# Neighbour-max graph layer, then masked graph attention, over eight batches

A Trainium2 kernel in raw Bass, and a series of changes to it. Each change is traced through the code, then its result is given.

Each batch has sixteen 128-row tiles, and the kernel walks one tile per step. Layer 0 normalises `x` into an HBM table, finds the first 25 neighbours of each node from the adjacency signs, gathers their rows and takes a maximum, while layer 1 runs masked attention for the batch before. The sync engine issues plain DMAs on one queue with its steps unrolled in Python; gpsimd issues the gathers; ACT, DVE and PE run the step bodies in device loops cut by `SECTIONS`, so a body's flags come from the `t` it was traced with. The next batch's row pairs go through `xn[0]` and `xn[1]` into `table[1 - tb]`. Many buffers are double, and all order between engines comes from cumulative semaphore counts such as `xn_in`, `hn_ready`, `hn_stored`, `adj_in` and `signed`.

## The inputs

The reference program's inputs, by name, type and shape:

~~~text
x: float32 [8, 2048, 256]
adj: int32 [8, 2048, 2048]
L0_gnn_W: float32 [512, 256]
L0_gnn_b: float32 [256]
L1_gnn_W: float32 [256, 256]
L1_gnn_a: float32 [512, 1]
~~~

## The kernel

This version passes the check below.

~~~python
from contextlib import ExitStack
import concourse.bass as bass
from concourse import mybir
fp32 = mybir.dt.float32
bf16 = mybir.dt.bfloat16
i32 = mybir.dt.int32
u8 = mybir.dt.uint8
ALU = mybir.AluOpType
ACT = mybir.ActivationFunctionType
AX = mybir.AxisListType
P = 128
NB, N, C = 8, 2048, 256
TILES = N // P
HALF = N // 2
KEEP = 25
ROWS = N + 1
WORD = 8
WORDS = N // WORD
CHUNKS = (9, 8, 8)
PAIRS = TILES // 2
EPS = 1e-5
SLOPE = 0.4
BLOCKED = 1e30
C_ID, C_PACK, C_KEY, C_IOTA = 0, P, P + 16, P + 16 + WORDS
C_COLS = C_IOTA + WORD
class Order:
    def __init__(self, sem):
        self.sem, self.n = sem, 0
    def mark(self, instruction):
        instruction.then_inc(self.sem, 1)
        self.n += 1
        return self.n
def graph_layers(nc, x, adj, W0, b0, W1, a1, const_f, const_i, out):
    ctx = ExitStack()
    with ctx:
        def sb(name, shape, dt):
            return ctx.enter_context(nc.sbuf_tensor(name, shape, dt))
        def ps(name, shape, dt):
            return ctx.enter_context(nc.psum_tensor(name, shape, dt))
        def sem(name):
            return ctx.enter_context(nc.semaphore(name))
        table = [nc.dram_tensor(f"h_table{u}", (ROWS, C), fp32).ap() for u in range(2)]
        edges_t = nc.dram_tensor("edges_t", (NB * N, N), u8).ap()
        x1_dram = nc.dram_tensor("x1_rows", (NB * N, C), fp32).ap()
        x_rows = x.rearrange("b n c -> (b n) c")
        adj_rows = adj.rearrange("b n m -> (b n) m")
        out_rows = out.rearrange("b n c -> (b n) c")
        cf = sb("cf", [P, C_COLS], fp32)
        cb = sb("cb", [P, P + 16], bf16)
        ci = sb("ci", [P, WORD], i32)
        ident, identb, pack = cf[:, C_ID:C_ID + P], cb[:, 0:P], cb[:, P:P + 16]
        w0 = sb("w0", [P, 4, C], fp32)
        w1 = sb("w1", [P, 2, C + 1], fp32)
        wa1 = sb("wa1", [P, 2, P], fp32)
        bias0 = sb("bias0", [1, C], fp32)
        ones = sb("ones", [1, P], fp32)
        zeros = sb("zeros", [1, 512], bf16)
        zrow = sb("zrow", [1, C], fp32)
        xn = [sb(f"xn{u}", [P, 2, C], fp32) for u in range(2)]
        bn6 = sb("bn6", [P, 3, 6], fp32)
        mv = [sb(f"mv{u}", [P, 3, 2], fp32) for u in range(2)]
        std = [sb(f"std{u}", [P, 3], fp32) for u in range(2)]
        rs = [sb(f"rs{u}", [P, 3], fp32) for u in range(2)]
        nmr = [sb(f"nmr{u}", [P, 3], fp32) for u in range(2)]
        lt = sb("lt", [P, 2, 3], fp32)
        ad = [sb(f"ad{u}", [P, N], i32) for u in range(2)]
        sg = sb("sg", [P, N], bf16)
        bits = sg[:, :].rearrange("p (m n) -> p m n", n=P)
        stage = sb("stage", [P, TILES, 8 * P], u8)
        wv = sb("wv", [P, WORDS], fp32)
        wt = sb("wt", [P, WORDS], fp32)
        top = sb("top", [P, 32], fp32)
        topi = sb("topi", [P, KEEP], i32)
        hi = sb("hi", [P, KEEP], i32)
        bt = sb("bt", [P, KEEP, WORD], i32)
        cand = sb("cand", [P, KEEP, WORD], fp32)
        cand2 = sb("cand2", [P, KEEP, WORD], fp32)
        top2 = sb("top2", [P, 32], fp32)
        idx = [sb(f"idx{u}", [P, KEEP], i32) for u in range(2)]
        gb = [sb(f"gb{c}", [P, n + (c > 0), C], fp32) for c, n in enumerate(CHUNKS)]
        xl = [sb(f"xl{u}", [P, C], fp32) for u in range(2)]
        hl = [sb(f"hl{u}", [P, 2, C], fp32) for u in range(2)]
        hcat = sb("hcat", [P, 4, P], fp32)
        x1 = [sb(f"x1_{u}", [P, C], fp32) for u in range(2)]
        y1 = sb("y1", [P, C], fp32)
        h1t = sb("h1t", [P, 2, P], fp32)
        h_acc = sb("h_acc", [P, TILES, C + 1], fp32)
        s1_acc = sb("s1_acc", [P, N], fp32)
        h_all = sb("h_all", [P, TILES, C + 1], fp32)
        s1_all = sb("s1_all", [P, N], fp32)
        s2p = sb("s2p", [P, TILES], fp32)
        s2n = sb("s2n", [P, TILES], fp32)
        edge = [sb(f"edge{u}", [P, 2, N], u8) for u in range(2)]
        nbt = sb("nbt", [P, N], bf16)
        val = [sb(f"val{u}", [P, N], fp32) for u in range(2)]
        lk = sb("lk", [P, N], fp32)
        ex = [sb(f"ex{u}", [P, HALF], fp32) for u in range(2)]
        hz = [sb(f"hz{u}", [P, C], fp32) for u in range(2)]
        m_t = sb("m_t", [P, 3], fp32)
        nb = sb("nb", [P, TILES], fp32)
        za = [sb(f"za{u}", [P, 2], fp32) for u in range(2)]
        zs = sb("zs", [P, 1], fp32)
        rz = sb("rz", [P, TILES], fp32)
        xo = sb("xo", [P, 8, C], fp32)
        go = sb("go", [P, 8, C], fp32)
        ps_av = ps("ps_av", [P, 8 * C], fp32)
        ps_c = ps("ps_c", [P, 1024], fp32)
        ps_t = ps("ps_t", [P, 512], fp32)
        ps_l = ps("ps_l", [P, 512], fp32)
        sgt = ps_c[:, :].bitcast(bf16)
        words = ps_c[:, 0:WORDS]
        S = {n: sem(n) for n in (
            "consts_in", "weights_ready", "ones_ready", "zrow_stored",
            "signed", "signs_transposed", "bits_ready", "edges_ready", "edges_stored", "words_done", "words_read",
            "idx_ready", "stats_ready", "std_ready", "norm_ready", "hn_ready",
            "agg_ready", "cat_transposed", "cat_ready", "out0_done", "y1_ready", "y1_transposed", "h1t_ready",
            "h_done", "h_saved", "h_copied", "s1_copied",
            "blocked_ready", "val_ready", "relu_ready", "leaky_ready", "exp_ready", "hz_ready", "av_done",
            "sweep_done", "gelu_done", "xo_in", "res_ready", "out_stored", "order",
            "sp_passed", "pool_passed", "dve_passed")}
        adj_in = [sem(f"adj_in{u}") for u in range(2)]
        xn_in = [sem(f"xn_in{u}") for u in range(2)]
        hn_stored = [sem(f"hn_stored{u}") for u in range(2)]
        l_in = [sem(f"l_in{u}") for u in range(2)]
        x1_stored = [sem(f"x1_stored{u}") for u in range(2)]
        edge_in = [sem(f"edge_in{u}") for u in range(2)]
        gathered = [sem(f"gathered{c}") for c in range(3)]
        maxed = [sem(f"maxed{c}") for c in range(3)]
        def lk_of(jj, drain):
            return gb[0][:, 0:8, :].rearrange("p k c -> p (k c)") if drain and jj else lk
        SECTIONS = {False: [(0, 0, 1), (2, 1, 4), (8, 4, 5), (10, 5, 7), (14, 7, 8)],
                    True: [(0, 0, 1), (2, 1, 4), (8, 4, 5), (10, 5, 6), (12, 6, 7), (14, 7, 8)]}
        def wait_apart(engine, name, semaphore, value):
            engine.wait_ge(semaphore, value)
            engine.sem_inc(S[name], 1)
        block = ctx.enter_context(nc.Block())
        @block.sync
        def _(sp):
            def load_adj(a, u):
                sp.dma_start(ad[u][:, :], adj_rows[bass.ds(a * P, P), :]).then_inc(adj_in[u], 16)
            def load_xn(m, u):
                sp.dma_start(xn[u][:, :, :], x_rows[bass.ds(m * 2 * P, 2 * P), :].rearrange("(k p) c -> p k c", p=P)
                             ).then_inc(xn_in[u], 16)
            def store_hn(tb, k, m, u):
                wait_apart(sp, "sp_passed", S["hn_ready"], m + 1)
                sp.dma_start(table[tb][k * 2 * P:(k + 1) * 2 * P, :].rearrange("(k p) c -> p k c", p=P),
                             xn[u][:, :, :]).then_inc(hn_stored[u], 16)
            def load_l(tb, b, t, u):
                sp.dma_start(xl[u][:, :], x_rows[bass.ds(b * N + t * P, P), :]).then_inc(l_in[u], 16)
                sp.dma_start(hl[u][:, 0, :], table[tb][t * P:(t + 1) * P, :]).then_inc(l_in[u], 16)
            def load_edge(bt_, t, u):
                sp.dma_start(edge[u][:, :, :], edges_t[bass.ds(bt_ * N + (t % 8) * 2 * P, 2 * P), :]
                             .rearrange("(k p) n -> p k n", p=P)).then_inc(edge_in[u], 16)
            sp.dma_start(cf[:, :], const_f).then_inc(S["consts_in"], 16)
            load_xn(0, 0)
            load_xn(1, 1)
            load_adj(0, 0)
            load_adj(1, 1)
            sp.dma_start(ci[:, :], const_i).then_inc(S["consts_in"], 16)
            sp.dma_start(w0[:, :, :], W0.rearrange("(k p) o -> p k o", p=P)).then_inc(S["consts_in"], 16)
            sp.dma_start(w1[:, :, 0:C], W1.rearrange("(k p) o -> p k o", p=P)).then_inc(S["consts_in"], 16)
            sp.dma_start(bias0[:, :], b0.rearrange("(a o) -> a o", a=1)).then_inc(S["consts_in"], 16)
            sp.dma_start(val[0][:, 0:2 * C], a1.rearrange("f a -> a f").partition_broadcast(P)
                         if False else a1.rearrange("f a -> a f").to_broadcast([P, 2 * C])).then_inc(S["consts_in"], 16)
            sp.sem_inc(S["edges_stored"], 16)
            for m in range(PAIRS):
                store_hn(0, m, m, m % 2)
                if m + 2 < PAIRS:
                    wait_apart(sp, "sp_passed", hn_stored[m % 2], 16 * (m // 2 + 1))
                    load_xn(m + 2, m % 2)
                if m % 2:
                    a = m // 2
                    wait_apart(sp, "sp_passed", S["signed"], a + 1)
                    load_adj(2 + a, a % 2)
            wait_apart(sp, "sp_passed", S["ones_ready"], 1)
            for tb in range(2):
                sp.dma_start(table[tb][N:ROWS, :], zrow[:, :]).then_inc(S["zrow_stored"], 16)
            for u in range(2):
                wait_apart(sp, "sp_passed", hn_stored[u], 16 * PAIRS // 2)
            load_l(0, 0, 0, 0)
            def store_edges(b, q):
                g4 = b * 4 + q
                wait_apart(sp, "sp_passed", S["edges_ready"], g4 * 4 + 4)
                wait_apart(sp, "sp_passed", S["edges_stored"], g4 * 16 + 16)
                at = 4 * P * (q % 2)
                sp.dma_start(edges_t.rearrange("(b m p) n -> b p m n", p=P, m=TILES)[bass.ds(b, 1)]
                             .rearrange("b p m n -> p (b m) n")[:, :, q * 4 * P:(q + 1) * 4 * P],
                             stage[:, :, at:at + 4 * P]).then_inc(S["edges_stored"], 16)
            store_edges(0, 0)
            def step(b, tb, t, n, a, l, e, w, last):
                v = b * TILES + t
                u = t % 2
                if n:
                    m = (b + 1) * PAIRS + t
                    wait_apart(sp, "sp_passed", hn_stored[u], (b + 1) * 64 + t // 2 * 16)
                    load_xn(m, u)
                if e:
                    nt = (t + 1) % 16
                    eb = b - 1 + (t + 1) // 16
                    if t == 15:
                        wait_apart(sp, "sp_passed", S["edges_stored"], 16 * 4 * eb + 16 * 5)
                    if w:
                        wait_apart(sp, "sp_passed", S["blocked_ready"], (b - 1) * 32 + 2 * t)
                    load_edge(eb, nt, nt % 2)
                if l and not (type(b) is int and b == NB - 1 and t == 15):
                    wait_apart(sp, "sp_passed", S["cat_transposed"], v)
                    wait_apart(sp, "sp_passed", S["stats_ready"], PAIRS + v)
                    if t == 15:
                        for k in range(2):
                            wait_apart(sp, "sp_passed", hn_stored[k], b * 64 + 128)
                        load_l(1 - tb, b + 1, 0, 0)
                    else:
                        load_l(tb, b, t + 1, (t + 1) % 2)
                if a:
                    wait_apart(sp, "sp_passed", S["signed"], v + 5)
                    load_adj(v + 6, u)
                if l:
                    wait_apart(sp, "sp_passed", S["stats_ready"], PAIRS + v + 1)
                    sp.dma_start(x1_dram[bass.ds(v * P, P), :], x1[u][:, :]).then_inc(x1_stored[u], 16)
                if n:
                    if t == 0:
                        wait_apart(sp, "sp_passed", maxed[2], b * TILES + 1)
                        wait_apart(sp, "sp_passed", S["cat_transposed"], b * TILES)
                    store_hn(1 - tb, t, m, u)
                if t % 4 == 3 and l and not (last and t == 15):
                    store_edges(b + (t + 1) // 16, (t + 1) // 4 % 4)
            def load_xo(bt_, h, f):
                wait_apart(sp, "sp_passed", S["res_ready"], f)
                for u in range(2):
                    wait_apart(sp, "sp_passed", x1_stored[u], bt_ * 128 + 128)
                sp.dma_start(xo[:, :, :], x1_dram[bass.ds(bt_ * N + h * HALF, HALF), :]
                             .rearrange("(k p) c -> p k c", p=P)).then_inc(S["xo_in"], 16)
            def store_out(bt_, h, f):
                wait_apart(sp, "sp_passed", S["res_ready"], f + 1)
                sp.dma_start(out_rows[bass.ds(bt_ * N + h * HALF, HALF), :].rearrange("(k p) c -> p k c", p=P),
                             go[:, :, :]).then_inc(S["out_stored"], 16)
            def round_(b, tb, first=False, last=False, drain=False):
                for t in range(TILES):
                    step(b, tb, t, n=t < 8 and not last and not drain, a=not drain and not (last and t >= 10),
                         l=not drain, e=(not first or t == 15) and not (drain and t == 15), w=not first and not (type(b) is int and b == 1 and t == 0), last=last)
                    if not first:
                        if t == 3:
                            if not (type(b) is int and b == 1):
                                store_out(b - 2, 1, b * 2 - 3)
                            load_xo(b - 1, 0, b * 2 - 2)
                        if t == 11:
                            store_out(b - 1, 0, b * 2 - 2)
                            load_xo(b - 1, 1, b * 2 - 1)
            round_(0, 0, first=True)
            round_(1, 1)
            with sp.Fori(2, NB - 2, 2) as b:
                round_(b, 0)
                round_(b + 1, 1)
            round_(NB - 2, 0)
            round_(NB - 1, 1, last=True)
            round_(NB, 0, drain=True)
            store_out(NB - 1, 1, 2 * NB - 1)
            wait_apart(sp, "sp_passed", S["out_stored"], 16 * 2 * NB)
        @block.gpsimd
        def _(pool):
            nc.gpsimd.memset(zeros[:, :], 0.0).then_inc(S["ones_ready"], 2)
            pool.wait_ge(S["zrow_stored"], 32)
            with pool.Fori(0, NB, 2) as b2:
                for tb in range(2):
                    b = b2 + tb
                    for u in range(2):
                        wait_apart(pool, "pool_passed", hn_stored[u], b * 64 + 64)
                    with pool.Fori(0, PAIRS) as i:
                        for u in range(2):
                            g = b * TILES + i * 2 + u
                            wait_apart(pool, "pool_passed", S["idx_ready"], g + 1)
                            k = 0
                            for c, n in enumerate(CHUNKS):
                                wait_apart(pool, "pool_passed", maxed[c], g + 1)
                                for s in range(n):
                                    pool.indirect_dma_start(gb[c][:, s + (c > 0), :], None, table[tb],
                                                            bass.IndirectOffsetOnAxis(idx[u][:, k:k + 1], 0)
                                                            ).then_inc(gathered[c], 16)
                                    k += 1
        @block.scalar
        def _(act):
            def sign(k, a, u):
                act.wait_ge(adj_in[u], k * 16 + 16)
                act.wait_ge(S["words_done"], a)
                nc.scalar.activation(sg[:, :], ad[u][:, :], ACT.Sign).then_inc(S["signed"], 1)
            def evacuate_signs(a, col):
                act.wait_ge(S["signs_transposed"], a + 1)
                nc.scalar.activation(bits, sgt.rearrange("p (m n) -> p m n", n=P), ACT.Square).then_inc(S["bits_ready"], 1)
                act.wait_ge(S["edges_stored"], a // 4 * 16)
                nc.scalar.activation(stage[:, :, bass.ds(col, P)], sgt.rearrange("p (m n) -> p m n", n=P), ACT.Relu
                                     ).then_inc(S["edges_ready"], 1)
            def root(q, u, cols):
                act.wait_ge(S["stats_ready"], q + 1)
                nc.scalar.activation(std[u][:, cols], mv[u][:, cols, 1], ACT.Sqrt, bias=EPS).then_inc(S["std_ready"], 1)
            def norm_pair(q, m, u):
                act.wait_ge(S["norm_ready"], q + 1)
                for k in range(2):
                    ins = nc.scalar.activation(xn[u][:, k, :], xn[u][:, k, :], ACT.Relu,
                                               bias=nmr[u][:, k:k + 1], scale=rs[u][:, k:k + 1])
                ins.then_inc(S["hn_ready"], 1)
            act.wait_ge(S["consts_in"], 16 * 6)
            for m in range(PAIRS):
                u = m % 2
                act.wait_ge(xn_in[u], 16 * (m // 2 + 1))
                root(m, u, slice(0, 2))
                norm_pair(m, m, u)
                if m % 2:
                    sign(m // 4, m // 2, m // 2 % 2)
                    evacuate_signs(m // 2, m // 2 * P)
            def blocked(i, k, jj, u, cols):
                act.wait_ge(edge_in[u], k * 16 + 16)
                act.wait_ge(S["val_ready"], i)
                nc.scalar.activation(nbt[:, cols], edge[u][:, jj, cols], ACT.Identity, scale=BLOCKED, bias=-BLOCKED
                                     ).then_inc(S["blocked_ready"], 1)
            def relu_part(i, j, jj, sweep, drain):
                w = HALF if sweep else N
                act.wait_ge(S["val_ready"], i + 1)
                act.wait_ge(S["exp_ready"], i - drain)
                nc.scalar.activation(lk_of(jj, drain)[:, 0:w], val[jj][:, 0:w], ACT.Relu, scale=1 - SLOPE,
                                     bias=s2p[:, bass.ds(j, 1)]).then_inc(S["relu_ready"], 1)
            def exp_part(i, j, jj, sweep, drain):
                act.wait_ge(S["leaky_ready"], i + 1)
                act.wait_ge(S["av_done"], i)
                bias, q = nb[:, bass.ds(j, 1)], lk_of(jj, drain)
                if sweep == 0:
                    nc.scalar.activation(ex[jj][:, :], q[:, 0:HALF], ACT.Exp, bias=bias, accum_out=za[jj][:, 0:1])
                    nc.scalar.activation(q[:, HALF:N], q[:, HALF:N], ACT.Exp, bias=bias, accum_out=za[jj][:, 1:2]
                                         ).then_inc(S["exp_ready"], 1)
                else:
                    nc.scalar.activation(ex[jj][:, :], q[:, 0:HALF], ACT.Exp, bias=bias).then_inc(S["exp_ready"], 1)
            def flush(f):
                act.wait_ge(S["sweep_done"], f + 1)
                act.wait_ge(S["out_stored"], f * 16)
                nc.scalar.activation(go[:, :, :], ps_av[:, :].rearrange("p (k c) -> p k c", c=C), ACT.Gelu
                                     ).then_inc(S["gelu_done"], 1)
            def step(b, i, u, t, n, a, l, new, old, fl, drain):
                v = b * TILES + i * 2 + u
                k = b * PAIRS + i
                it = (b - 1) * 32 + i * 4 + u * 2
                sweep, before = t // 8 % 2, (t - 1) // 8 % 2
                j = i * 4 + u * 2 - 16 * sweep
                j1 = j - 1 if t % 8 else 15
                j2 = j - 2 if t % 8 else 14
                cols = slice(HALF, N) if sweep else slice(0, N)
                if new:
                    blocked(it, k - PAIRS, 0, u, cols)
                if fl is not None:
                    flush(fl)
                if old:
                    exp_part(it - 2, j2, 0, before, drain)
                if l:
                    act.wait_ge(S["cat_transposed"], v + 1)
                    nc.scalar.copy(hcat[:, :, :], ps_t[:, :].rearrange("p (k n) -> p k n", n=P)).then_inc(S["cat_ready"], 1)
                if old:
                    relu_part(it - 1, j1, 1, before, drain)
                if a:
                    sign(k + 2, v + 4, u)
                if new:
                    blocked(it + 1, k - PAIRS, 1, u, cols)
                if l:
                    root(PAIRS + v, u, slice(0 if n else 2, 3))
                if a:
                    evacuate_signs(v + 4, (v + 4) % 8 * P)
                if l:
                    act.wait_ge(S["y1_transposed"], v + 1)
                    nc.scalar.activation(h1t[:, :, :], ps_t[:, 0:C].rearrange("p (k n) -> p k n", n=P), ACT.Relu
                                         ).then_inc(S["h1t_ready"], 1)
                if old:
                    exp_part(it - 1, j1, 1, before, drain)
                if t == 0 and new:
                    act.wait_ge(S["h_saved"], b * TILES)
                    act.wait_ge(S["hz_ready"], (b - 1) * 32)
                    nc.scalar.copy(h_all[:, :, :], h_acc[:, :, :]).then_inc(S["h_copied"], 1)
                if l:
                    act.wait_ge(S["h_done"], v + 1)
                    if not (type(b) is int and b == 0):
                        act.wait_ge(S["s1_copied"], b)
                        act.wait_ge(S["h_copied"], b)
                    nc.scalar.copy(h_acc[:, bass.ds(i * 2 + u, 1), :].rearrange("p a c -> p (a c)"), ps_l[:, 0:C + 1])
                    nc.scalar.copy(s1_acc[:, bass.ds((i * 2 + u) * P, P)], ps_l[:, 384:384 + P]).then_inc(S["h_saved"], 1)
                if new:
                    relu_part(it, j, 0, sweep, drain)
                if n:
                    norm_pair(PAIRS + v, (b + 1) * PAIRS + i * 2 + u, u)
            def round_(b, first=False, last=False, drain=False):
                def pair(i, t0):
                    for u in range(2):
                        t = t0 + u
                        one = type(b) is int and b == 1
                        fl = {1: b * 2 - 3, 9: b * 2 - 2}.get(t) if not first and not (one and t == 1) else None
                        step(b, i, u, t, n=t < 8 and not last and not drain, a=not drain and not (last and t >= 12),
                             l=not drain, new=not first, old=not first and not (one and t == 0), fl=fl, drain=drain)
                for t0, i0, end in SECTIONS[last]:
                    if end == i0 + 1:
                        pair(i0, t0)
                    else:
                        with act.Fori(i0, end) as i:
                            pair(i, t0)
            round_(0, first=True)
            round_(1)
            with act.Fori(2, NB - 1) as b:
                round_(b)
            round_(NB - 1, last=True)
            round_(NB, drain=True)
            step(NB + 1, 0, 0, 0, n=False, a=False, l=False, new=False, old=True, fl=None, drain=True)
            flush(2 * NB - 1)
        @block.vector
        def _(dve):
            order = S["order"]
            V = nc.vector
            def end_order(o):
                dve.wait_ge(order, o.n)
                dve.sem_clear(order)
            def statistics(o, src, slot, u, ready=None):
                n = o.mark(V.bn_stats(bn6[:, slot, :], src))
                dve.wait_ge(order, n)
                ins = V.bn_aggr(mv[u][:, slot, :], bn6[:, slot, :])
                if ready is not None:
                    ins.then_inc(ready, 1)
                else:
                    o.mark(ins)
            def normaliser(o, q, u, cols):
                mean, var = mv[u][:, cols, 0], mv[u][:, cols, 1]
                dve.wait_ge(S["std_ready"], q + 1)
                dve.wait_ge(order, o.n)
                n = o.mark(V.reciprocal(rs[u][:, cols], std[u][:, cols]))
                dve.wait_ge(order, n)
                n = o.mark(V.tensor_tensor(lt[:, 0, cols], rs[u][:, cols], rs[u][:, cols], ALU.mult))
                dve.wait_ge(order, n)
                n = o.mark(V.scalar_tensor_tensor(out=lt[:, 1, cols], in0=var, scalar=EPS, in1=lt[:, 0, cols],
                                                  op0=ALU.add, op1=ALU.mult))
                dve.wait_ge(order, n)
                n = o.mark(V.tensor_scalar(lt[:, 0, cols], lt[:, 1, cols], -0.5, 1.5, ALU.mult, ALU.add))
                dve.wait_ge(order, n)
                n = o.mark(V.tensor_tensor(rs[u][:, cols], rs[u][:, cols], lt[:, 0, cols], ALU.mult))
                dve.wait_ge(order, n)
                V.scalar_tensor_tensor(out=nmr[u][:, cols], in0=mean, scalar=-1.0, in1=rs[u][:, cols],
                                       op0=ALU.mult, op1=ALU.mult).then_inc(S["norm_ready"], 1)
            def read_words(o, a):
                dve.wait_ge(S["words_done"], a + 1)
                n = o.mark(V.scalar_tensor_tensor(out=wt[:, :], in0=words, scalar=0.0, in1=cf[:, C_KEY:C_KEY + WORDS],
                                                  op0=ALU.is_gt, op1=ALU.mult))
                dve.wait_ge(order, n)
                V.tensor_tensor(wv[:, :], wt[:, :], words, ALU.add).then_inc(S["words_read"], 1)
            def search(o, a, u, find_words, find_nodes):
                nodes = cand[:, :, :].rearrange("p k w -> p (k w)")
                work = cand2[:, :, :].rearrange("p k w -> p (k w)")
                nw = nn = o.n
                if find_words:
                    wait_apart(dve, "dve_passed", S["words_read"], a + 1)
                if find_nodes:
                    dve.wait_ge(order, nn)
                    nn = o.mark(V.tensor_tensor(cand2[:, :, :], hi[:, :].unsqueeze(2).to_broadcast([P, KEEP, WORD]),
                                                cf[:, C_IOTA:C_IOTA + WORD].unsqueeze(1).to_broadcast([P, KEEP, WORD]),
                                                ALU.subtract))
                if find_words:
                    dve.wait_ge(order, nw)
                    nw = o.mark(V.max(top[:, 0:8], wv[:, :]))
                if find_nodes:
                    dve.wait_ge(order, nn)
                    nn = o.mark(V.scalar_tensor_tensor(out=cand[:, :, :], in0=bt[:, :, :], scalar=0.0,
                                                       in1=cand2[:, :, :], op0=ALU.is_gt, op1=ALU.mult))
                if find_words:
                    dve.wait_ge(order, nw)
                    nw = o.mark(V.match_replace(wt[:, :], top[:, 0:8], wv[:, :], 0.0))
                if find_nodes:
                    dve.wait_ge(order, nn)
                    nn = o.mark(V.max(top2[:, 0:8], nodes))
                for r in range(1, 4):
                    if find_words:
                        dve.wait_ge(order, nw)
                        nw = o.mark(V.max(top[:, 8 * r:8 * r + 8], wt[:, :]))
                    if find_nodes:
                        dve.wait_ge(order, nn)
                        nn = o.mark(V.match_replace(work, top2[:, 8 * r - 8:8 * r], nodes if r == 1 else work, 0.0))
                    if find_words and r < 3:
                        dve.wait_ge(order, nw)
                        nw = o.mark(V.match_replace(wt[:, :], top[:, 8 * r:8 * r + 8], wt[:, :], 0.0))
                    if find_words and r == 3:
                        dve.wait_ge(order, nw)
                        nw = o.mark(V.tensor_copy(topi[:, :], top[:, 0:KEEP]))
                    if find_nodes:
                        dve.wait_ge(order, nn)
                        nn = o.mark(V.max(top2[:, 8 * r:8 * r + 8], work))
                if find_words:
                    dve.wait_ge(order, nw)
                    o.mark(V.tensor_scalar(hi[:, :], topi[:, :], 5, 0xFFFF8, ALU.logical_shift_right, ALU.bitwise_and))
                    o.mark(V.tensor_tensor(bt[:, :, :], topi[:, :].unsqueeze(2).to_broadcast([P, KEEP, WORD]),
                                           ci[:, :].unsqueeze(1).to_broadcast([P, KEEP, WORD]), ALU.bitwise_and))
                if find_nodes:
                    dve.wait_ge(order, nn)
                    V.tensor_scalar(idx[u][:, :], top2[:, 0:KEEP], -1.0, float(N), ALU.mult, ALU.add
                                    ).then_inc(S["idx_ready"], 1)
            def chunk_max(o, c, g, u=0):
                dve.wait_ge(gathered[c], (g + 1) * (16 * CHUNKS[c]))
                if c > 0:
                    dve.wait_ge(maxed[c - 1], g + 2)
                dst = gb[c + 1][:, 0, :] if c < 2 else hl[u][:, 1, :]
                if c == 2:
                    dve.wait_ge(S["cat_transposed"], g)
                V.tensor_reduce(dst, gb[c][:, :, :].rearrange("p k c -> p c k"), AX.X, ALU.max).then_inc(maxed[c], 1)
            o = Order(order)
            V.memset(zrow[:, :], 0.0)
            V.memset(ones[:, :], 1.0).then_inc(S["ones_ready"], 1)
            for c in range(3):
                dve.sem_inc(maxed[c], 1)
            dve.wait_ge(S["consts_in"], 16 * 6)
            o.mark(V.tensor_copy(cb[:, :], cf[:, 0:P + 16]))
            for k in range(2):
                n = o.mark(V.tensor_tensor(lk[:, 0:2 * C].rearrange("p (a o) -> p a o", a=2),
                                           w1[:, k, 0:C].unsqueeze(1).to_broadcast([P, 2, C]),
                                           val[0][:, 0:2 * C].rearrange("p (a o) -> p a o", a=2), ALU.mult))
                dve.wait_ge(order, n)
                n = o.mark(V.tensor_reduce(m_t[:, 0:2], lk[:, 0:2 * C].rearrange("p (a o) -> p a o", a=2), AX.X, ALU.add))
                dve.wait_ge(order, n)
                o.mark(V.tensor_copy(w1[:, k, C:C + 1], m_t[:, 1:2]))
                n = o.mark(V.tensor_copy(wa1[:, k, :], m_t[:, 0:1].to_broadcast([P, P])))
                dve.wait_ge(order, n)
            V.engine_nop().then_inc(S["weights_ready"], 1)
            for m in range(PAIRS):
                u = m % 2
                dve.wait_ge(xn_in[u], 16 * (m // 2 + 1))
                if m >= 2:
                    dve.wait_ge(S["hn_ready"], m - 1)
                dve.wait_ge(order, o.n)
                statistics(o, xn[u][:, 0, :], 0, u)
                statistics(o, xn[u][:, 1, :], 1, u, S["stats_ready"])
                if m >= 1:
                    normaliser(o, m - 1, 1 - u, slice(0, 2))
                if m in (2, 4, 6):
                    a = m // 2 - 1
                    read_words(o, a)
                    search(o, a, (a + 1) % 2, True, a > 0)
            normaliser(o, PAIRS - 1, 1, slice(0, 2))
            chunk_max(o, 0, 0)
            chunk_max(o, 1, 0)
            end_order(o)
            def item_value(o, i, j, jj, sweep):
                if not (type(i) is int and i < 2):
                    wait_apart(dve, "dve_passed", S["leaky_ready"], i - 1)
                wait_apart(dve, "dve_passed", S["blocked_ready"], i + 1)
                if sweep:
                    V.tensor_tensor(val[jj][:, 0:HALF], nbt[:, HALF:N], s1_all[:, HALF:N], ALU.add
                                    ).then_inc(S["val_ready"], 1)
                    return
                n = o.mark(V.tensor_tensor_reduce(out=val[jj][:, :], in0=nbt[:, :], in1=s1_all[:, :], scale=1.0,
                                                  scalar=-3e38, op0=ALU.add, op1=ALU.max, accum_out=m_t[:, 0:1]))
                dve.wait_ge(order, n)
                o.mark(V.tensor_scalar(m_t[:, 1:2], m_t[:, 0:1], SLOPE - 1, s2n[:, bass.ds(j, 1)], ALU.mult, ALU.add))
                n = o.mark(V.tensor_scalar(m_t[:, 2:3], m_t[:, 0:1], -SLOPE, None, ALU.mult))
                dve.wait_ge(order, n)
                V.scalar_tensor_tensor(out=nb[:, bass.ds(j, 1)], in0=m_t[:, 1:2], scalar=0.0, in1=m_t[:, 2:3],
                                       op0=ALU.min, op1=ALU.add).then_inc(S["val_ready"], 1)
            def item_leaky(o, i, jj, sweep, drain):
                w, q = HALF if sweep else N, lk_of(jj, drain)
                dve.wait_ge(S["relu_ready"], i + 1)
                V.scalar_tensor_tensor(out=q[:, 0:w], in0=val[jj][:, 0:w], scalar=SLOPE, in1=q[:, 0:w],
                                       op0=ALU.mult, op1=ALU.add).then_inc(S["leaky_ready"], 1)
            def item_rows(o, i, j, jj, sweep):
                if sweep == 0:
                    dve.wait_ge(S["exp_ready"], i + 1)
                    n = o.mark(V.tensor_tensor(zs[:, :], za[jj][:, 0:1], za[jj][:, 1:2], ALU.add))
                    dve.wait_ge(order, n)
                    n = o.mark(V.reciprocal(rz[:, bass.ds(j, 1)], zs[:, :]))
                    dve.wait_ge(order, n)
                dve.wait_ge(S["av_done"], i)
                V.tensor_scalar(hz[jj][:, :], h_all[:, bass.ds(j, 1), 0:C].rearrange("p a c -> p (a c)"),
                                rz[:, bass.ds(j, 1)], None, ALU.mult).then_inc(S["hz_ready"], 1)
            def flush(o, f):
                dve.wait_ge(S["gelu_done"], f + 1)
                dve.wait_ge(S["xo_in"], f * 16 + 16)
                dve.wait_ge(order, o.n)
                V.tensor_tensor(go[:, :, :], go[:, :, :], xo[:, :, :], ALU.add).then_inc(S["res_ready"], 1)
            def take_over(o, b):
                dve.wait_ge(S["h_saved"], b * TILES)
                o.mark(V.tensor_scalar(s2p[:, :], h_acc[:, :, C], 1 - SLOPE, None, ALU.mult))
                n = o.mark(V.tensor_scalar(s2n[:, :], h_acc[:, :, C], SLOPE - 1, None, ALU.mult))
                V.tensor_copy(s1_all[:, :], s1_acc[:, :]).then_inc(S["s1_copied"], 1)
                dve.wait_ge(order, n)
                wait_apart(dve, "dve_passed", S["s1_copied"], b)
            def step(o, b, i, u, t, n, words, nodes, l, g, new, old, fl, drain):
                v = b * TILES + i * 2 + u
                it = (b - 1) * 32 + i * 4 + u * 2
                sweep, before = t // 8 % 2, (t - 1) // 8 % 2
                j = i * 4 + u * 2 - 16 * sweep
                j1 = j - 1 if t % 8 else 15
                j2 = j - 2 if t % 8 else 14
                if words:
                    read_words(o, v + 3)
                if l:
                    chunk_max(o, 2, v, u)
                if new and t:
                    item_value(o, it, j, 0, sweep)
                if old:
                    item_rows(o, it - 2, j2, 0, before)
                if l:
                    dve.wait_ge(S["out0_done"], v + 1)
                    dve.wait_ge(l_in[u], (b * PAIRS + i) * 32 + 32)
                    dve.wait_ge(x1_stored[u], (b * PAIRS + i) * 16)
                    n1 = o.mark(V.scalar_tensor_tensor(out=x1[u][:, :], in0=ps_l[:, 0:C], scalar=0.0,
                                                       in1=xl[u][:, :], op0=ALU.max, op1=ALU.add))
                    if n:
                        m = (b + 1) * PAIRS + i * 2 + u
                        dve.wait_ge(xn_in[u], (b + 1) * 64 + i * 16 + 16)
                        dve.wait_ge(S["hn_ready"], m - 1)
                        n2 = o.mark(V.bn_stats(bn6[:, 0, :], xn[u][:, 0, :]))
                        n3 = o.mark(V.bn_stats(bn6[:, 1, :], xn[u][:, 1, :]))
                    dve.wait_ge(order, n1)
                    n1 = o.mark(V.bn_stats(bn6[:, 2, :], x1[u][:, :]))
                    if n:
                        dve.wait_ge(order, n3)
                        o.mark(V.bn_aggr(mv[u][:, 0, :], bn6[:, 0, :]))
                        o.mark(V.bn_aggr(mv[u][:, 1, :], bn6[:, 1, :]))
                    dve.wait_ge(order, n1)
                    V.bn_aggr(mv[u][:, 2, :], bn6[:, 2, :]).then_inc(S["stats_ready"], 1)
                if old:
                    item_leaky(o, it - 1, 1, before, drain)
                if new and not t:
                    take_over(o, b)
                    item_value(o, it, j, 0, sweep)
                if g:
                    chunk_max(o, 0, v + 1)
                if fl is not None:
                    flush(o, fl)
                if l:
                    normaliser(o, PAIRS + v, u, slice(0 if n else 2, 3))
                    dve.wait_ge(S["norm_ready"], PAIRS + v + 1)
                    V.tensor_scalar(y1[:, :], x1[u][:, :], rs[u][:, 2:3], nmr[u][:, 2:3], ALU.mult, ALU.add
                                    ).then_inc(S["y1_ready"], 1)
                if new:
                    item_value(o, it + 1, j + 1, 1, sweep)
                if old and not t:
                    item_rows(o, it - 1, j1, 1, before)
                if nodes:
                    search(o, v + 3, u, words, nodes)
                if new and not t:
                    dve.wait_ge(S["h_copied"], b)
                    o.mark(V.memset(zs[:, :], 0.0))
                if old and t:
                    item_rows(o, it - 1, j1, 1, before)
                if new:
                    item_leaky(o, it, 0, sweep, drain)
                if g:
                    chunk_max(o, 1, v + 1)
            def round_(b, first=False, last=False, drain=False):
                def pair(i, t0):
                    o = Order(order)
                    for u in range(2):
                        t = t0 + u
                        one = type(b) is int and b == 1
                        fl = {1: b * 2 - 3, 9: b * 2 - 2}.get(t) if not first and not (one and t == 1) else None
                        step(o, b, i, u, t, n=t < 8 and not last and not drain,
                             words=not drain and not (last and t >= 13), nodes=not drain and not (last and t >= 14),
                             l=not drain, g=not drain and not (last and t == 15),
                             new=not first, old=not first and not (one and t == 0), fl=fl, drain=drain)
                    end_order(o)
                for t0, i0, end in SECTIONS[last]:
                    if end == i0 + 1:
                        pair(i0, t0)
                    else:
                        with dve.Fori(i0, end) as i:
                            pair(i, t0)
            round_(0, first=True)
            round_(1)
            with dve.Fori(2, NB - 1) as b:
                round_(b)
            round_(NB - 1, last=True)
            round_(NB, drain=True)
            o = Order(order)
            step(o, NB + 1, 0, 0, 0, n=False, words=False, nodes=False, l=False, g=False, new=False, old=True,
                 fl=None, drain=True)
            flush(o, 2 * NB - 1)
        @block.tensor
        def _(pe):
            T = nc.tensor
            def transpose_signs(a):
                pe.wait_ge(S["signed"], a + 1)
                pe.wait_ge(S["edges_ready"], a)
                pe.wait_ge(S["words_read"], a)
                for m in range(TILES):
                    ins = T.transpose(sgt[:, m * P:(m + 1) * P], sg[:, m * P:(m + 1) * P], identb)
                ins.then_inc(S["signs_transposed"], 1)
            def make_words(a):
                pe.wait_ge(S["bits_ready"], a + 1)
                pe.wait_ge(S["edges_ready"], a + 1)
                for m in range(TILES):
                    ins = T.matmul(words[:, m * 16:(m + 1) * 16], bits[:, m, :], pack, start=True, stop=True)
                ins.then_inc(S["words_done"], 1)
            def av(i, jj):
                pe.wait_ge(S["exp_ready"], i + 1)
                pe.wait_ge(S["hz_ready"], i + 1)
                for k in range(8):
                    ins = T.matmul(ps_av[:, k * C:(k + 1) * C], ex[jj][:, k * P:(k + 1) * P], hz[jj][:, :],
                                   start=False, stop=False)
                ins.then_inc(S["av_done"], 1)
            def open_sweep(f):
                if not (type(f) is int and f == 0):
                    pe.wait_ge(S["gelu_done"], f)
                for k in range(4):
                    T.matmul(ps_av[:, k * 512:(k + 1) * 512], zeros[0:1, 0:P], zeros[0:1, :], start=True, stop=False)
            def close_sweep():
                for k in range(4):
                    ins = T.matmul(ps_av[:, k * 512:(k + 1) * 512], zeros[0:1, 0:P], zeros[0:1, :], start=False, stop=True)
                ins.then_inc(S["sweep_done"], 1)
            def step(b, i, u, t, a, l, old):
                v = b * TILES + i * 2 + u
                it = (b - 1) * 32 + i * 4 + u * 2
                if l:
                    pe.wait_ge(l_in[u], (b * PAIRS + i) * 32 + 32)
                    pe.wait_ge(maxed[2], v + 2)
                    for k in range(4):
                        ins = T.transpose(ps_t[:, k * P:(k + 1) * P], hl[u][:, k // 2, k % 2 * P:(k % 2 + 1) * P], ident)
                    ins.then_inc(S["cat_transposed"], 1)
                    pe.wait_ge(S["cat_ready"], v + 1)
                    pe.wait_ge(S["h_saved"], v)
                    for k in range(4):
                        T.matmul(ps_l[:, 0:C], hcat[:, k, :], w0[:, k, :], start=k == 0, stop=False)
                    T.matmul(ps_l[:, 0:C], ones[:, :], bias0[:, :], start=False, stop=True).then_inc(S["out0_done"], 1)
                if old and t % 8 == 1:
                    open_sweep(b * 2 - 2 + t // 8)
                if old:
                    av(it - 2, 0)
                if a:
                    transpose_signs(v + 4)
                if l:
                    pe.wait_ge(S["y1_ready"], v + 1)
                    for k in range(2):
                        ins = T.transpose(ps_t[:, k * P:(k + 1) * P], y1[:, k * P:(k + 1) * P], ident)
                    ins.then_inc(S["y1_transposed"], 1)
                if a:
                    make_words(v + 4)
                if l:
                    pe.wait_ge(S["h1t_ready"], v + 1)
                    for k in range(2):
                        T.matmul(ps_l[:, 0:C + 1], h1t[:, k, :], w1[:, k, :], start=k == 0, stop=k == 1)
                    for k in range(2):
                        ins = T.matmul(ps_l[:, 384:384 + P], wa1[:, k, :], h1t[:, k, :], start=k == 0, stop=k == 1)
                    ins.then_inc(S["h_done"], 1)
                if old:
                    av(it - 1, 1)
                    if t % 8 == 0:
                        close_sweep()
            pe.sem_inc(S["av_done"], 1)
            pe.wait_ge(S["consts_in"], 16 * 6)
            pe.wait_ge(S["ones_ready"], 3)
            pe.wait_ge(S["weights_ready"], 1)
            for a in range(4):
                transpose_signs(a)
                make_words(a)
            def round_(b, first=False, last=False, drain=False):
                def pair(i, t0):
                    for u in range(2):
                        t = t0 + u
                        step(b, i, u, t, a=not drain and not (last and t >= 12), l=not drain,
                             old=not first and not (type(b) is int and b == 1 and t == 0))
                for t0, i0, end in SECTIONS[last]:
                    if end == i0 + 1:
                        pair(i0, t0)
                    else:
                        with pe.Fori(i0, end) as i:
                            pair(i, t0)
            round_(0, first=True)
            round_(1)
            with pe.Fori(2, NB - 1) as b:
                round_(b)
            round_(NB - 1, last=True)
            round_(NB, drain=True)
            step(NB + 1, 0, 0, 0, a=False, l=False, old=True)
def constants():
    import numpy as np
    f = np.zeros((P, C_COLS), np.float32)
    f[:, C_ID:C_ID + P] = np.eye(P)
    f[:, C_KEY:C_KEY + WORDS] = (WORDS - np.arange(WORDS)) * (1 << WORD)
    f[:, C_IOTA:C_IOTA + WORD] = np.arange(WORD)
    for m in range(P):
        f[m, C_PACK + m // WORD] = 2.0 ** (WORD - 1 - m % WORD)
    i = np.zeros((P, WORD), np.int32)
    i[:, :] = 1 << (WORD - 1 - np.arange(WORD))
    return {"const_f": f, "const_i": i}
def kernel(x, adj, L0_gnn_W, L0_gnn_b, L1_gnn_W, L1_gnn_a):
    import numpy as np
    import concourse.bacc as bacc
    from concourse.bass_utils import run_bass_kernel_spmd
    nc = bacc.Bacc("TRN2", target_bir_lowering=False, num_devices=1)
    given = {"x": x, "adj": adj, "L0_gnn_W": L0_gnn_W, "L0_gnn_b": L0_gnn_b, "L1_gnn_W": L1_gnn_W,
             "L1_gnn_a": L1_gnn_a, **constants()}
    arrays = {f"in_{k}": np.ascontiguousarray(v) for k, v in given.items()}
    args = [nc.dram_tensor(k, a.shape, mybir.dt.from_np(a.dtype), kind="ExternalInput").ap() for k, a in arrays.items()]
    out = nc.dram_tensor("out_0", (NB, N, C), fp32, kind="ExternalOutput").ap()
    graph_layers(nc, *args, out)
    return run_bass_kernel_spmd(nc, [arrays], core_ids=[0]).results[0]["out_0"]
~~~

## The check

Each version is built for the chip and then run in the instruction-level simulator with its race detector on. The run must end, and the outputs must be finite and agree with the reference within bounds. A version can fail by a data race (a PSUM bank conflict among them), a semaphore race, a deadlock, NaN or inf, wrong values, a read of memory that it has not written, or a refusal by the build. The simulator fills memory that was never written with NaN and refuses most reads of bytes that still belong to an earlier tile.

## Change 1, to the kernel above

~~~diff
--- before.py
+++ after.py
@@ -18,6 +18,7 @@
 WORDS = N // WORD
 CHUNKS = (9, 8, 8)
 PAIRS = TILES // 2
+N_FIRST = 6
 EPS = 1e-5
 SLOPE = 0.4
 BLOCKED = 1e30
@@ -128,7 +129,7 @@
         maxed = [sem(f"maxed{c}") for c in range(3)]
         def lk_of(jj, drain):
             return gb[0][:, 0:8, :].rearrange("p k c -> p (k c)") if drain and jj else lk
-        SECTIONS = {False: [(0, 0, 1), (2, 1, 4), (8, 4, 5), (10, 5, 7), (14, 7, 8)],
+        SECTIONS = {False: [(0, 0, 1), (2, 1, 3), (6, 3, 4), (8, 4, 5), (10, 5, 7), (14, 7, 8)],
                     True: [(0, 0, 1), (2, 1, 4), (8, 4, 5), (10, 5, 6), (12, 6, 7), (14, 7, 8)]}
         def wait_apart(engine, name, semaphore, value):
             engine.wait_ge(semaphore, value)
@@ -191,8 +192,8 @@
                 v = b * TILES + t
                 u = t % 2
                 if n:
-                    m = (b + 1) * PAIRS + t
-                    wait_apart(sp, "sp_passed", hn_stored[u], (b + 1) * 64 + t // 2 * 16)
+                    m = (b + 1) * PAIRS + t - N_FIRST
+                    wait_apart(sp, "sp_passed", hn_stored[u], (b + 1) * 64 + (t - N_FIRST) // 2 * 16)
                     load_xn(m, u)
                 if e:
                     nt = (t + 1) % 16
@@ -218,10 +219,10 @@
                     wait_apart(sp, "sp_passed", S["stats_ready"], PAIRS + v + 1)
                     sp.dma_start(x1_dram[bass.ds(v * P, P), :], x1[u][:, :]).then_inc(x1_stored[u], 16)
                 if n:
-                    if t == 0:
+                    if t == N_FIRST:
                         wait_apart(sp, "sp_passed", maxed[2], b * TILES + 1)
                         wait_apart(sp, "sp_passed", S["cat_transposed"], b * TILES)
-                    store_hn(1 - tb, t, m, u)
+                    store_hn(1 - tb, t - N_FIRST, m, u)
                 if t % 4 == 3 and l and not (last and t == 15):
                     store_edges(b + (t + 1) // 16, (t + 1) // 4 % 4)
             def load_xo(bt_, h, f):
@@ -236,7 +237,7 @@
                              go[:, :, :]).then_inc(S["out_stored"], 16)
             def round_(b, tb, first=False, last=False, drain=False):
                 for t in range(TILES):
-                    step(b, tb, t, n=t < 8 and not last and not drain, a=not drain and not (last and t >= 10),
+                    step(b, tb, t, n=0 <= t - N_FIRST < PAIRS and not last and not drain, a=not drain and not (last and t >= 10),
                          l=not drain, e=(not first or t == 15) and not (drain and t == 15), w=not first and not (type(b) is int and b == 1 and t == 0), last=last)
                     if not first:
                         if t == 3:
@@ -388,7 +389,7 @@
                         t = t0 + u
                         one = type(b) is int and b == 1
                         fl = {1: b * 2 - 3, 9: b * 2 - 2}.get(t) if not first and not (one and t == 1) else None
-                        step(b, i, u, t, n=t < 8 and not last and not drain, a=not drain and not (last and t >= 12),
+                        step(b, i, u, t, n=0 <= t - N_FIRST < PAIRS and not last and not drain, a=not drain and not (last and t >= 12),
                              l=not drain, new=not first, old=not first and not (one and t == 0), fl=fl, drain=drain)
                 for t0, i0, end in SECTIONS[last]:
                     if end == i0 + 1:
@@ -600,8 +601,8 @@
                     n1 = o.mark(V.scalar_tensor_tensor(out=x1[u][:, :], in0=ps_l[:, 0:C], scalar=0.0,
                                                        in1=xl[u][:, :], op0=ALU.max, op1=ALU.add))
                     if n:
-                        m = (b + 1) * PAIRS + i * 2 + u
-                        dve.wait_ge(xn_in[u], (b + 1) * 64 + i * 16 + 16)
+                        m = (b + 1) * PAIRS + i * 2 + u - N_FIRST
+                        dve.wait_ge(xn_in[u], (b + 1) * 64 + (i - N_FIRST // 2) * 16 + 16)
                         dve.wait_ge(S["hn_ready"], m - 1)
                         n2 = o.mark(V.bn_stats(bn6[:, 0, :], xn[u][:, 0, :]))
                         n3 = o.mark(V.bn_stats(bn6[:, 1, :], xn[u][:, 1, :]))
@@ -649,7 +650,7 @@
                         t = t0 + u
                         one = type(b) is int and b == 1
                         fl = {1: b * 2 - 3, 9: b * 2 - 2}.get(t) if not first and not (one and t == 1) else None
-                        step(o, b, i, u, t, n=t < 8 and not last and not drain,
+                        step(o, b, i, u, t, n=0 <= t - N_FIRST < PAIRS and not last and not drain,
                              words=not drain and not (last and t >= 13), nodes=not drain and not (last and t >= 14),
                              l=not drain, g=not drain and not (last and t == 15),
                              new=not first, old=not first and not (one and t == 0), fl=fl, drain=drain)
~~~

The change moves the loading, normalising and storing of the next batch's `xn` pairs from steps 0–7 to steps `N_FIRST` to 13, and splits `SECTIONS` accordingly. Two things are to be checked: whether every engine runs the `n` work at the same steps with matching `xn_in`, `hn_stored` and `hn_ready` counts, and whether `table[1 - tb]` is complete before the next batch's gathers and `load_l` read it.

ACT and DVE take `t` from `t0 + u`; the sync engine unrolls sixteen steps. Section (2, 1, 3) is traced with t = 2 and 3, where `0 <= t - N_FIRST < PAIRS` is false, and runs steps 2–5. Sections (6, 3, 4), (8, 4, 5) and (10, 5, 7) run steps 6–13, all true; (14, 7, 8) gives 8 and 9, false. The sync engine's flag is true on the same 6–13. At step 6 + d it loads pair (b+1)\*8 + d and lifts `xn_in[u]` to (b+1)\*64 + d//2\*16 + 16, which equals DVE's `(i - N_FIRST // 2) * 16 + 16` term. `norm_pair` uses only `q` and `u`, and its increment is the `m + 1` that `store_hn` awaits. Steps and counts agree.

Before the first store at step 6 the sync engine waits `maxed[2]` at b\*16 + 1 and `cat_transposed` at b\*16, so batch b - 1 has finished reading `table[1 - tb]`. Each batch adds 64 to each `hn_stored[u]`. The gathers of batch b + 1 wait for (b+1)\*64 + 64, and `load_l` at `t == 15` for b\*64 + 128, the same total. Step 13 issues the last store, so both find a complete table.

Verdict: it passes the check.

Result: the version passed the check.

## Change 2, to the kernel above

~~~diff
--- before.py
+++ after.py
@@ -192,7 +192,7 @@
                 u = t % 2
                 if n:
                     m = (b + 1) * PAIRS + t
-                    wait_apart(sp, "sp_passed", hn_stored[u], (b + 1) * 64 + t // 2 * 16)
+                    wait_apart(sp, "sp_passed", S["hn_ready"], m - 1)
                     load_xn(m, u)
                 if e:
                     nt = (t + 1) % 16
~~~

The change makes the sync engine's `step` wait on `hn_ready` at `m - 1`, instead of on `hn_stored[u]`, before `load_xn` refills `xn[u]`. Two things are to be checked: whether the earlier `store_hn` has finished reading `xn[u]` when the new load writes it, and whether the remaining `hn_stored` waits still establish that every table row has landed before it is read.

`store_hn` for pair m - 2 itself waited `hn_ready` at m - 1, so the new wait is already met. It shows that ACT and DVE are done with `xn[u]`, not that the store has read it. Store and load both come from the sync queue, and each side's slowest dimension has 128 entries, so both use sixteen engines with the same partitions on each. The Trainium skill's page "DMA: Bandwidth & Descriptors" states that within one queue of one engine descriptors start in order, and that when a later one completes an earlier one has finished reading. A write after a read needs exactly that, so the refill cannot overtake the store's read.

In the steps no `hn_stored` wait names a single store any more. The prologue loop keeps its waits of 16, 32 and 48, with one store per `hn_stored[u]` in flight; the other waits ask for totals: 64 after that loop, b\*64 + 64 on gpsimd, b\*64 + 128 at `t == 15`. The sync engine passes the prologue or `t == 15` total before it issues the next batch's first store, so no later increment can fill it. Every row has landed before `load_l` or a gather reads the table.

Verdict: it passes the check.

Result: the version passed the check.

## Change 3, to the kernel above

~~~diff
--- before.py
+++ after.py
@@ -164,6 +164,8 @@
                          if False else a1.rearrange("f a -> a f").to_broadcast([P, 2 * C])).then_inc(S["consts_in"], 16)
             sp.sem_inc(S["edges_stored"], 16)
             for m in range(PAIRS):
+                if m == 2:
+                    load_adj(1, 1)
                 store_hn(0, m, m, m % 2)
                 if m + 2 < PAIRS:
                     wait_apart(sp, "sp_passed", hn_stored[m % 2], 16 * (m // 2 + 1))
~~~

The change adds a `load_adj(1, 1)` to the sync engine's prologue loop at `m == 2`, keeping the one issued before the loop. Two things are to be checked: whether each count of `adj_in[1]` that `sign` awaits means that its own tile has landed, and whether every load into `ad[1]` is ordered against the `sign` activation that reads that buffer.

`sign` expects `adj_in[1]` at 16 for tile 1, 32 for tile 3, 48 for tile 5. Tile 1 is loaded twice, so tile 3 brings 48 and later counts are met one load early. The Trainium skill's page "DMA: Bandwidth & Descriptors" says a semaphore increment lands only after every earlier write of its engine; these 128-partition transfers use all sixteen. Before `sign(1, 3, 1)` ACT waits `xn_in[1]` at 64: `load_xn(7, 1)`, issued two iterations after `load_adj(3, 1)`. In the rounds, `cat_transposed` at v + 1 precedes `sign` and rests on `l_in[u]` for tile v, whose `load_l` follows the load of tile v + 4. Each tile has landed.

Before the repeated load the sync engine waited `hn_stored[0]` at 16, from a store issued behind the first load, so the two writes are ordered. `sign(0, 1, 1)` follows `norm_pair` for pair 3, whose `norm_ready` DVE gives only after `xn_in[0]` reaches 48. That is `load_xn(4, 0)`, issued behind the repeated load. `load_adj(3, 1)` waits `signed` at 2, later ones at the count of the tile that they replace.

Verdict: it passes the check.

Result: the version passed the check.
